# Pre-norm graph attention layer with masked softmax, output projection and residual

A Trainium2 kernel in raw Bass, and a series of changes to it. Each change is traced through the code, then its result is given.

The kernel normalises `x`, projects queries, keys and values for eight heads, and splits q and k into three bf16 parts, which are stacked in six matching slots along the partitions of `QS` and `KS`. The tensor engine scores each head twice: by target, so that the vector engine can find each masked row maximum, and by neighbour, with the negated maximum as extra contraction rows, so that the scalar engine's `Exp` output can feed the product with `V`. For the last eight tiles scored by neighbour the vector engine, not the tensor engine, adds the mask. The softmax sums come from the columns of ones in `V`; they are transposed, inverted, spread back over partitions and multiplied into `U` before the output projection. All eight PSUM banks are reused through the phases, and explicit semaphores order every handover between engines.

## The reference

~~~python
import numpy as np
import jax
import jax.numpy as jnp
def _softmax(x, axis=-1):
    return jax.nn.softmax(x, axis=axis)
def _gelu(x):
    return jax.nn.gelu(x, approximate=True)
def _silu(x):
    return jax.nn.silu(x)
def _sigmoid(x):
    return jax.nn.sigmoid(x)
def _layernorm(x, axis=-1, eps=1e-05):
    m = jnp.mean(x, axis=axis, keepdims=True)
    v = jnp.var(x, axis=axis, keepdims=True)
    return (x - m) / jnp.sqrt(v + eps)
def _scatter_add(tgt, idx, src, axis=0):
    return tgt.at[idx].add(src)
def _segment_sum(src, seg, n):
    return jax.ops.segment_sum(src, seg, n)
kernel_name = 'mk_adj_preln_d1_adj_r2_3db841'
def setup_inputs(seed: int=0):
    np.random.seed(seed)
    _w = jnp.asarray
    def _rec_inputs():
        import jax
        import jax.numpy as jnp
        _gk = jax.random.key(seed)
        x = -0.001547 + 1.001 * jax.random.normal(jax.random.fold_in(_gk, 1), (512, 128), jnp.float32)
        _a = jax.random.bernoulli(jax.random.fold_in(_gk, 2), 0.00390625, (512, 512))
        _a = jnp.logical_or(_a, jnp.swapaxes(_a, -1, -2))
        _a = jnp.logical_or(_a, jnp.eye(512, dtype=bool))
        adj = _a.astype(jnp.int32)
        return (x, adj)
    x, adj = _rec_inputs()
    def _L0_gnn_setup():
        import jax, jax.numpy as jnp
        import numpy as np
        BT, BN, D, H = (512, 512, 128, 8)
        DH = D // H
        key = jax.random.key(seed)
        ks = jax.random.split(key, 16)
        s = 1.0 / np.sqrt(D)
        return {'h_target': jax.random.normal(ks[0], (BT, D), jnp.float32), 'h_neigh': jax.random.normal(ks[1], (BN, D), jnp.float32), 'adjacency': jax.random.randint(ks[2], (BT, BN), 0, 2, jnp.int32), 'edge_types': jax.random.randint(ks[3], (BT, BN), 0, 2, jnp.int32), 'Wq': jax.random.normal(ks[4], (D, D), jnp.float32) * s, 'bq': jnp.zeros((D,), jnp.float32), 'Wk': jax.random.normal(ks[5], (D, D), jnp.float32) * s, 'bk': jnp.zeros((D,), jnp.float32), 'Wv': jax.random.normal(ks[6], (D, D), jnp.float32) * s, 'bv': jnp.zeros((D,), jnp.float32), 'Wo': jax.random.normal(ks[7], (D, D), jnp.float32) * s, 'bo': jnp.zeros((D,), jnp.float32), 'E': jax.random.normal(ks[8], (2, D), jnp.float32)}
    _L0_gnn_all = _L0_gnn_setup()
    _L0_gnn_in = {k: v for k, v in _L0_gnn_all.items() if k in ('h_neigh', 'Wq', 'bq', 'Wk', 'bk', 'Wv', 'bv', 'Wo', 'bo', 'E')}
    del _L0_gnn_all
    return {'x': x, 'adj': adj, 'L0_gnn_h_neigh': _L0_gnn_in['h_neigh'], 'L0_gnn_Wq': _L0_gnn_in['Wq'], 'L0_gnn_bq': _L0_gnn_in['bq'], 'L0_gnn_Wk': _L0_gnn_in['Wk'], 'L0_gnn_bk': _L0_gnn_in['bk'], 'L0_gnn_Wv': _L0_gnn_in['Wv'], 'L0_gnn_bv': _L0_gnn_in['bv'], 'L0_gnn_Wo': _L0_gnn_in['Wo'], 'L0_gnn_bo': _L0_gnn_in['bo'], 'L0_gnn_E': _L0_gnn_in['E']}
def reference(x, adj, L0_gnn_h_neigh, L0_gnn_Wq, L0_gnn_bq, L0_gnn_Wk, L0_gnn_bk, L0_gnn_Wv, L0_gnn_bv, L0_gnn_Wo, L0_gnn_bo, L0_gnn_E):
    import jax
    import jax.numpy as jnp
    def _L0_gnn_ref(h_target, h_neigh, adjacency, edge_types, Wq, bq, Wk, bk, Wv, bv, Wo, bo, E):
        import jax, jax.numpy as jnp
        import numpy as np
        BT, BN, D, H = (512, 512, 128, 8)
        DH = D // H
        Bt, d = h_target.shape
        Bn = h_neigh.shape[0]
        msg = h_neigh[None, :, :] + E[edge_types]
        q = (h_target @ Wq.T + bq).reshape(Bt, H, DH)
        k = (msg @ Wk.T + bk).reshape(Bt, Bn, H, DH)
        v = (msg @ Wv.T + bv).reshape(Bt, Bn, H, DH)
        scores = jnp.einsum('bhd,bnhd->bhn', q, k) / np.sqrt(DH).astype(np.float32)
        mask = adjacency[:, None, :] == 0
        scores = jnp.where(mask, jnp.float32(-1000000000.0), scores)
        attn = jax.nn.softmax(scores, axis=-1)
        attn = jnp.where(mask, jnp.float32(0.0), attn)
        out = jnp.einsum('bhn,bnhd->bhd', attn, v).reshape(Bt, d)
        return out @ Wo.T + bo
    h = jnp.maximum(_layernorm(x, axis=-1), 0.0)
    x = x + _L0_gnn_ref(h, L0_gnn_h_neigh, adj, adj, L0_gnn_Wq, L0_gnn_bq, L0_gnn_Wk, L0_gnn_bk, L0_gnn_Wv, L0_gnn_bv, L0_gnn_Wo, L0_gnn_bo, L0_gnn_E)
    return x
_drawn_inputs = setup_inputs
def setup_inputs(seed=0):
    import zlib
    import numpy as np
    out = dict(_drawn_inputs(seed))
    spreads = {'L0_gnn_bq': (0.0, 0.368),
     'L0_gnn_bk': (0.0, 0.8),
     'L0_gnn_bv': (0.0, 0.1),
     'L0_gnn_bo': (0.0, 0.1)}
    factors = {}
    for name, (base, spread) in spreads.items():
        noise = np.random.default_rng([zlib.crc32(name.encode()), seed]).standard_normal(out[name].shape)
        drawn = base * np.exp(spread * noise) if base else spread * noise
        out[name] = jnp.asarray(drawn.astype(out[name].dtype))
    for name, factor in factors.items():
        out[name] = (out[name] * factor).astype(out[name].dtype)
    return out
~~~

## The kernel

This version passes the check below.

~~~python
from contextlib import ExitStack
import concourse.bass as bass
from concourse import mybir
B, N, D, H = 512, 512, 128, 8
DH = D // H
P = 128
BT, NT = B // P, N // P
PARTS = 3
Q_SLOTS = (0, 1, 2, 0, 1, 0)
K_SLOTS = (2, 1, 0, 1, 0, 0)
Q_PLACES = (0, 1, 2)
K_PLACES = (2, 1, 0)
SLOT_RUNS = ((0, 3), (3, 2), (5, 1))
PICKED = 2
PAIR_ROWS = DH * len(Q_SLOTS)
MAX_ROWS = 2
STACK = PAIR_ROWS + MAX_ROWS
G = 2
HG = H // G
CT = P // HG
MASKED = -(2.0**30)
FLOOR = -(2.0**29)
TINY = 1e-30
EPS = 1e-5
A_BANKS = (0, 1, 7)
A_AHEAD = 8
B_BANKS = (2, 3, 4)
ACC_BANK, MAX_BANK, MISC_BANK = 5, 6, 7
PV_AT = H * NT - A_AHEAD
K_BANKS, Q_BANKS, HT_BANK, WARM_BANK, V_BANK = (0, 1), (2, 5), 3, 6, 7
PICK_BANKS = {"k": (4, 6), "q": (1, 3)}
POOL_TILE = 2
PIECES = ((0, 3), (3, BT - 3))
HALVES = 2
HB = B // HALVES
TAIL_ACC, TAIL_SUMS, TAIL_SPREAD, TAIL_OUT = (5, 0), (1, 6), (7, 2), (3, 4)
WARM_UP = 9
KEEP_WARM = 1
DVE_MASKED = H * NT - A_AHEAD
def gnn_kernel(nc, x_in, adj_b, adj_n, pack_k, pack_w, bias_rows, out):
    f32, bf16, i32 = mybir.dt.float32, mybir.dt.bfloat16, mybir.dt.int32
    ACT = mybir.ActivationFunctionType
    ALU = mybir.AluOpType
    ctx = ExitStack()
    with ctx:
        def sb(name, shape, dt=f32):
            return ctx.enter_context(nc.sbuf_tensor(name, shape, dt))
        def sem(name):
            return ctx.enter_context(nc.semaphore(name))
        part_dram = {
            "q": nc.dram_tensor("q_parts_dram", (PARTS, D, B), bf16, kind="Internal").ap(),
            "k": nc.dram_tensor("k_parts_dram", (PARTS, D, N), bf16, kind="Internal").ap(),
        }
        xt = sb("xt", [P, BT, D])
        xn = sb("xn", [P, BT, D])
        stats = sb("stats", [P, BT, 6])
        mean_var = sb("mean_var", [P, BT, 2])
        std = sb("std", [P, BT])
        rstd = sb("rstd", [P, BT])
        eps = sb("eps", [P, 1])
        warm = sb("warm", [P, 1])
        warm2 = sb("warm2", [P, 1])
        hT = sb("hT", [P, B])
        pk = sb("pk", [P, N + D + 4])
        hnT, wkT = pk[:, 0:N], pk[:, N:N + D]
        bq_col, bk_col, e1_col = (pk[:, N + D + i:N + D + i + 1] for i in range(3))
        pw = sb("pw", [P, 4 * D])
        wqT, wvT = pw[:, 0:D], pw[:, D:2 * D]
        brow = sb("brow", [P, 2 * D])
        bv_row, bo_row = brow[:, 0:D], brow[:, D:2 * D]
        msgT = sb("msgT", [P, N])
        parts = {"q": sb("q_parts", [P, PARTS, B], bf16), "k": sb("k_parts", [P, PARTS, N], bf16)}
        QS = sb("QS", [P, H, B], bf16)
        KS = sb("KS", [P, H, N], bf16)
        adj_b_sb = sb("adj_b_sb", [P, BT * N], i32)
        adj_n_sb = sb("adj_n_sb", [P, NT * B], i32)
        mask_b = sb("mask_b", [P, BT, N], bf16)
        mask_n = sb("mask_n", [P, NT, B], bf16)
        V = sb("V", [P, NT, H, CT])
        masked_scores = sb("masked_scores", [P, len(A_BANKS), N], bf16)
        masked_n = sb("masked_n", [P, H * NT - DVE_MASKED, B])
        row_max = sb("row_max", [P, H, BT])
        max_parts = sb("max_parts", [P, H, BT, MAX_ROWS], bf16)
        prob = sb("prob", [P, H, NT, B])
        ident = sb("ident", [P, P])
        ident16 = sb("ident16", [P, P], bf16)
        minus16 = sb("minus16", [P, P], bf16)
        warm_up = sb("warm_up", [P, 512], bf16)
        pick = {"q": sb("q_pick", [P, PARTS, PICKED, PAIR_ROWS], bf16),
                "k": sb("k_pick", [P, PARTS, PICKED, PAIR_ROWS], bf16)}
        pick_sum = sb("pick_sum", [P, HG])
        U = sb("U", [P, G, B])
        recip = sb("recip", [P, G, BT * HG])
        tiny = sb("tiny", [P, 1])
        ctxT = sb("ctxT", [P, G, B])
        resid = sb("resid", [P, BT, D])
        partial = sb("partial", [P, BT, D])
        y = sb("y", [P, BT, D])
        ps = ctx.enter_context(nc.psum_tensor("ps", [P, 8, 512], f32))
        x_loaded, pk_loaded, pw_loaded, rows_loaded = (
            sem("x_loaded"), sem("pk_loaded"), sem("pw_loaded"), sem("rows_loaded"))
        adj_b_loaded, adj_n_loaded = sem("adj_b_loaded"), sem("adj_n_loaded")
        part_written = {"q": sem("q_part_written"), "k": sem("k_part_written")}
        stacked = {"q": sem("q_stacked"), "k": sem("k_stacked")}
        stored = [sem(f"stored{i}") for i in range(HALVES)]
        eps_set, idents_zero, idents_ready, pick_ready, ones_ready = (
            sem("eps_set"), sem("idents_zero"), sem("idents_ready"), sem("pick_ready"), sem("ones_ready"))
        msg_ready, stats_ready, mean_ready, std_ready, rstd_ready, xn_ready = (
            sem("msg_ready"), sem("stats_ready"), sem("mean_ready"), sem("std_ready"), sem("rstd_ready"),
            sem("xn_ready"))
        xT_ready, hT_ready = sem("xT_ready"), sem("hT_ready")
        projected = {"q": sem("q_projected"), "k": sem("k_projected")}
        part_ready = {"q": sem("q_part_ready"), "k": sem("k_part_ready")}
        part_taken = {"q": sem("q_part_taken"), "k": sem("k_part_taken")}
        half_ready = {"q": sem("q_half_ready"), "k": sem("k_half_ready")}
        half_taken = {"q": sem("q_half_taken"), "k": sem("k_half_taken")}
        picked = {"q": sem("q_picked"), "k": sem("k_picked")}
        pick_placed = {"q": sem("q_pick_placed"), "k": sem("k_pick_placed")}
        warm_set, picks_zero, picks_set = sem("warm_set"), sem("picks_zero"), sem("picks_set")
        v_projected, v_ready = sem("v_projected"), sem("v_ready")
        mask_b_ready, mask_n_ready, mask_b_pool_ready, mask_n_pool_ready = (
            sem("mask_b_ready"), sem("mask_n_ready"), sem("mask_b_pool_ready"), sem("mask_n_pool_ready"))
        masked_ready = sem("masked_ready")
        scores_b, max_found, high_ready, max_split, max_turned, max_placed = (
            sem("scores_b"), sem("max_found"), sem("high_ready"), sem("max_split"), sem("max_turned"),
            sem("max_placed"))
        scores_n, exp_done, pv_done, u_ready = sem("scores_n"), sem("exp_done"), sem("pv_done"), sem("u_ready")
        sums_turned, tiny_ready, recip_ready, recip_spread, ctx_ready = (
            sem("sums_turned"), sem("tiny_ready"), sem("recip_ready"), sem("recip_spread"), sem("ctx_ready"))
        out_projected, resid_ready, partial_ready, y_ready = (
            sem("out_projected"), sem("resid_ready"), sem("partial_ready"), sem("y_ready"))
        block = ctx.enter_context(nc.Block())
        @block.sync
        def _(sp):
            sp.dma_start(xt[:, :, :], x_in).then_inc(x_loaded, 16)
            sp.dma_start(pw[:, :], pack_w).then_inc(pw_loaded, 16)
            for name in ("k", "q"):
                sp.wait_ge(part_ready[name], PARTS)
                sp.wait_ge(half_ready[name], PARTS)
                sp.dma_start(part_dram[name].rearrange("s f b -> f s b"), parts[name][:, :, :]).then_inc(
                    part_written[name], 16)
            for name, stack, slots, places in (("k", KS, K_SLOTS, K_PLACES), ("q", QS, Q_SLOTS, Q_PLACES)):
                sp.wait_ge(part_written[name], 16)
                rows = part_dram[name].rearrange("s (d h) b -> (s d) h b", h=H)
                for slot, length in SLOT_RUNS:
                    place = places[slots[slot]]
                    sp.dma_start(stack[DH * slot:DH * (slot + length), PICKED:H, :],
                                 rows[DH * place:DH * (place + length), PICKED:H, :]).then_inc(stacked[name], 16)
            sp.wait_ge(y_ready, 1)
            sp.dma_start(out[:, 0:PIECES[0][1] * D], y[:, 0:PIECES[0][1], :]).then_inc(stored[0], 16)
            sp.wait_ge(stored[0], 16)
        @block.gpsimd
        def _(pool):
            nc.gpsimd.memset(eps[:, :], EPS).then_inc(eps_set, 1)
            nc.gpsimd.memset(ident[:, :], 0.0)
            nc.gpsimd.memset(ident16[:, :], 0.0)
            nc.gpsimd.memset(minus16[:, :], 0.0)
            nc.gpsimd.memset(pick_sum[:, :], 0.0).then_inc(idents_zero, 1)
            pool.wait_ge(idents_zero, 1)
            for m, value in ((ident16, 1.0), (ident, 1.0), (minus16, -1.0)):
                nc.gpsimd.affine_select(out=m[:, :], in_=m[:, :], compare_op=ALU.not_equal, fill=value, base=0,
                                        pattern=[[-1, P]], channel_multiplier=1).then_inc(idents_ready, 1)
            nc.gpsimd.affine_select(out=pick_sum[:, :], in_=pick_sum[:, :], compare_op=ALU.not_equal, fill=1.0,
                                    base=-DH, pattern=[[-CT, HG]], channel_multiplier=1).then_inc(pick_ready, 1)
            nc.gpsimd.memset(V[:, :, :, :], 1.0).then_inc(ones_ready, 1)
            nc.gpsimd.memset(tiny[:, :], TINY).then_inc(tiny_ready, 1)
            pool.wait_ge(tiny_ready, 1)
            for j in range(HG):
                nc.gpsimd.memset(tiny[j * CT:j * CT + DH, :], 0.0).then_inc(tiny_ready, 1)
            pool.wait_ge(ones_ready, 1)
            nc.gpsimd.memset(KS[PAIR_ROWS:STACK, :, :], 1.0).then_inc(ones_ready, 1)
            pool.wait_ge(ones_ready, 2)
            pool.wait_ge(x_loaded, 16)
            pool.wait_ge(rows_loaded, 16)
            nc.gpsimd.tensor_tensor(resid[:, :, :], xt[:, :, :],
                                    bo_row.rearrange("p (t c) -> p t c", t=1).to_broadcast([P, BT, D]),
                                    ALU.add).then_inc(resid_ready, 1)
            pool.wait_ge(adj_b_loaded, 16)
            pool.wait_ge(resid_ready, 1)
            for t in range(POOL_TILE, BT):
                nc.gpsimd.tensor_scalar(mask_b[:, t, :], adj_b_sb[:, t * N:(t + 1) * N], 0.0, MASKED,
                                        ALU.is_equal, ALU.mult).then_inc(mask_b_pool_ready, 1)
            pool.wait_ge(adj_n_loaded, 16)
            for t in range(POOL_TILE, NT):
                nc.gpsimd.tensor_scalar(mask_n[:, t, :], adj_n_sb[:, t * B:(t + 1) * B], 0.0, MASKED,
                                        ALU.is_equal, ALU.mult).then_inc(mask_n_pool_ready, 1)
            for h in range(H):
                pool.wait_ge(max_found, (h + 1) * BT)
                nc.gpsimd.tensor_copy(max_parts[:, h, :, 0], row_max[:, h, :]).then_inc(high_ready, 1)
                pool.wait_ge(high_ready, h + 1)
                nc.gpsimd.tensor_tensor(max_parts[:, h, :, 1], row_max[:, h, :], max_parts[:, h, :, 0],
                                        ALU.subtract).then_inc(max_split, 1)
        @block.scalar
        def _(act):
            act.dma_start(pk[:, :], pack_k).then_inc(pk_loaded, 16)
            act.dma_start(brow[:, :], bias_rows.to_broadcast([P, 2 * D])).then_inc(rows_loaded, 16)
            act.dma_start(adj_b_sb[:, :], adj_b).then_inc(adj_b_loaded, 16)
            act.dma_start(adj_n_sb[:, :], adj_n).then_inc(adj_n_loaded, 16)
            act.wait_ge(eps_set, 1)
            nc.scalar.activation(warm[:, :], eps[:, :], ACT.Sqrt)
            def take_part(name, bank, bias, place, n):
                if n == 0:
                    act.wait_ge(projected[name], 1)
                else:
                    act.wait_ge(part_taken[name], n)
                nc.scalar.activation(parts[name][:, place, 0:HB], ps[:, bank, 0:HB], ACT.Identity,
                                     bias=bias).then_inc(part_ready[name], 1)
            def place_stack(name, stack, h):
                act.wait_ge(picked[name], h + 1)
                nc.scalar.activation(stack[0:PAIR_ROWS, h, :], ps[0:PAIR_ROWS, PICK_BANKS[name][h], :],
                                     ACT.Copy).then_inc(pick_placed[name], 1)
            act.wait_ge(mean_ready, 1)
            nc.scalar.activation(std[:, :], mean_var[:, :, 1], ACT.Sqrt, bias=eps[:, :]).then_inc(std_ready, 1)
            for n in range(PARTS):
                take_part("k", K_BANKS[0], bk_col, K_PLACES[n], n)
            for n in range(PARTS):
                take_part("q", Q_BANKS[0], bq_col, Q_PLACES[n], n)
                if n == 0:
                    place_stack("k", KS, 0)
            place_stack("q", QS, 0)
            place_stack("q", QS, 1)
            nc.scalar.activation(warm2[:, :], eps[:, :], ACT.Exp)
            def place_max(h):
                act.wait_ge(max_turned, h + 1)
                nc.scalar.activation(QS[PAIR_ROWS:STACK, h, :], ps[PAIR_ROWS:STACK, MAX_BANK, :],
                                     ACT.Copy).then_inc(max_placed, 1)
            place_max(0)
            for h in range(H):
                for t in range(NT):
                    k = h * NT + t
                    if k < DVE_MASKED:
                        act.wait_ge(scores_n, k + 1)
                        scores = ps[:, B_BANKS[k % len(B_BANKS)], :]
                    else:
                        act.wait_ge(masked_ready, k + 1 - DVE_MASKED)
                        scores = masked_n[:, k - DVE_MASKED, :]
                    nc.scalar.activation(prob[:, h, t, :], scores, ACT.Exp, scale=DH ** -0.5).then_inc(exp_done, 1)
                    if t == 1 and h + 1 < H:
                        place_max(h + 1)
                    if k == PV_AT + NT - 1:
                        act.wait_ge(pv_done, 1)
                        act.wait_ge(tiny_ready, 1 + HG)
                        nc.scalar.activation(U[:, 0, :], ps[:, ACC_BANK, :], ACT.Identity,
                                             bias=tiny[:, :]).then_inc(u_ready, 1)
            for i, (first, tiles) in enumerate(PIECES):
                act.wait_ge(pv_done, 2 + i)
                nc.scalar.activation(U[:, 1, first * P:(first + tiles) * P], ps[:, TAIL_ACC[i], 0:tiles * P],
                                     ACT.Identity, bias=tiny[:, :]).then_inc(u_ready, 1)
            act.wait_ge(y_ready, 2)
            act.dma_start(out[:, PIECES[1][0] * D:BT * D], y[:, PIECES[1][0]:BT, :]).then_inc(stored[1], 16)
            act.wait_ge(stored[1], 16)
        @block.vector
        def _(dve):
            nc.vector.memset(warm_up[:, :], 1.0).then_inc(warm_set, 1)
            nc.vector.memset(pick["q"][:, :, :, :], 0.0).then_inc(picks_zero, 1)
            nc.vector.memset(pick["k"][:, :, :, :], 0.0).then_inc(picks_zero, 1)
            dve.wait_ge(picks_zero, 2)
            dve.wait_ge(idents_ready, 1)
            by_head = ident16[:, :].rearrange("p (d h) -> p h d", h=H)
            for name, slots in (("q", Q_SLOTS), ("k", K_SLOTS)):
                for slot in range(len(slots)):
                    last = nc.vector.tensor_copy(
                        pick[name][:, slots[slot], :, DH * slot:DH * (slot + 1)], by_head[:, 0:PICKED, :])
            last.then_inc(picks_set, 1)
            dve.wait_ge(x_loaded, 16)
            for t in range(BT):
                last = nc.vector.bn_stats(stats[:, t, :], xt[:, t, :])
            last.then_inc(stats_ready, 1)
            dve.wait_ge(stats_ready, 1)
            for t in range(BT):
                last = nc.vector.bn_aggr(mean_var[:, t, :], stats[:, t, :])
            last.then_inc(mean_ready, 1)
            dve.wait_ge(pk_loaded, 16)
            nc.vector.tensor_scalar(msgT[:, :], hnT, e1_col, None, ALU.add).then_inc(msg_ready, 1)
            dve.wait_ge(std_ready, 1)
            nc.vector.reciprocal(rstd[:, :], std[:, :]).then_inc(rstd_ready, 1)
            dve.wait_ge(mean_ready, 1)
            dve.wait_ge(rstd_ready, 1)
            for t in range(BT):
                nc.vector.tensor_scalar(xn[:, t, :], xt[:, t, :], mean_var[:, t, 0:1], rstd[:, t:t + 1],
                                        ALU.subtract, ALU.mult).then_inc(xn_ready, 1)
            def take_part(name, bank, bias, place, n):
                if n == 0:
                    dve.wait_ge(projected[name], 2)
                else:
                    dve.wait_ge(half_taken[name], n)
                nc.vector.tensor_scalar(parts[name][:, place, HB:B], ps[:, bank, 0:HB], bias, None,
                                        ALU.add).then_inc(half_ready[name], 1)
            def place_v(t):
                nc.vector.tensor_tensor(
                    V[:, t, :, 0:DH], ps[:, V_BANK, t * D:(t + 1) * D].rearrange("p (h d) -> p h d", h=H),
                    bv_row.rearrange("p (h d) -> p h d", h=H), ALU.add).then_inc(v_ready, 1)
            take_part("k", K_BANKS[1], bk_col, K_PLACES[0], 0)
            dve.wait_ge(xT_ready, 1)
            nc.vector.tensor_scalar(hT[:, :], ps[:, HT_BANK, :], 0.0, None, ALU.max).then_inc(hT_ready, 1)
            take_part("k", K_BANKS[1], bk_col, K_PLACES[1], 1)
            dve.wait_ge(adj_b_loaded, 16)
            nc.vector.tensor_scalar(mask_b[:, 0:POOL_TILE, :],
                                    adj_b_sb[:, 0:POOL_TILE * N].rearrange("p (t n) -> p t n", n=N), 0.0, MASKED,
                                    ALU.is_equal, ALU.mult).then_inc(mask_b_ready, 1)
            take_part("k", K_BANKS[1], bk_col, K_PLACES[2], 2)
            dve.wait_ge(v_projected, 2)
            dve.wait_ge(ones_ready, 1)
            dve.wait_ge(rows_loaded, 16)
            for n in range(PARTS):
                take_part("q", Q_BANKS[1], bq_col, Q_PLACES[n], n)
                place_v(n)
            place_v(NT - 1)
            dve.wait_ge(picked["k"], PICKED)
            nc.vector.tensor_copy(KS[0:PAIR_ROWS, 1, :], ps[0:PAIR_ROWS, PICK_BANKS["k"][1], :]).then_inc(
                pick_placed["k"], 1)
            dve.wait_ge(adj_n_loaded, 16)
            nc.vector.tensor_scalar(mask_n[:, 0:POOL_TILE, :],
                                    adj_n_sb[:, 0:POOL_TILE * B].rearrange("p (t b) -> p t b", b=B), 0.0,
                                    MASKED, ALU.is_equal, ALU.mult).then_inc(mask_n_ready, 1)
            dve.wait_ge(mask_b_ready, 1)
            for h in range(H):
                for t in range(BT):
                    k = h * BT + t
                    if h == 0 and t >= POOL_TILE:
                        dve.wait_ge(mask_b_pool_ready, t + 1 - POOL_TILE)
                    dve.wait_ge(scores_b, k + 1)
                    nc.vector.tensor_tensor_reduce(
                        out=masked_scores[:, k % len(A_BANKS), :], in0=ps[:, A_BANKS[k % len(A_BANKS)], :], in1=mask_b[:, t, :],
                        scale=1.0, scalar=FLOOR, op0=ALU.add, op1=ALU.max,
                        accum_out=row_max[:, h, t:t + 1]).then_inc(max_found, 1)
            def invert_sums(step, bank, g, first, tiles):
                at = slice(first * HG, (first + tiles) * HG)
                dve.wait_ge(sums_turned, step + 1)
                nc.vector.reciprocal(recip[:, g, at], ps[:, bank, at]).then_inc(recip_ready, 1)
            def normalise(step, bank, g, first, tiles):
                at = slice(first * P, (first + tiles) * P)
                dve.wait_ge(recip_spread, step + 1)
                nc.vector.tensor_tensor(ctxT[:, g, at], ps[:, bank, at], U[:, g, at], ALU.mult).then_inc(ctx_ready, 1)
            def mask_scores(k):
                dve.wait_ge(scores_n, k + 1)
                nc.vector.tensor_tensor(masked_n[:, k - DVE_MASKED, :], ps[:, B_BANKS[k % len(B_BANKS)], :],
                                        mask_n[:, k % NT, :], ALU.add).then_inc(masked_ready, 1)
            for k in range(DVE_MASKED, H * NT - 1):
                mask_scores(k)
            invert_sums(0, MISC_BANK, 0, 0, BT)
            mask_scores(H * NT - 1)
            normalise(0, MISC_BANK, 0, 0, BT)
            invert_sums(1, TAIL_SUMS[0], 1, *PIECES[0])
            dve.wait_ge(out_projected, 1)
            dve.wait_ge(resid_ready, 1)
            nc.vector.tensor_tensor(partial[:, :, :], ps[:, MISC_BANK, :].rearrange("p (t c) -> p t c", t=BT),
                                    resid[:, :, :], ALU.add).then_inc(partial_ready, 1)
            def finish(i):
                tiles = slice(PIECES[i][0], sum(PIECES[i]))
                dve.wait_ge(out_projected, 2 + i)
                nc.vector.tensor_tensor(y[:, tiles, :],
                                        ps[:, TAIL_OUT[i], :].rearrange("p (t c) -> p t c", t=BT)[:, tiles, :],
                                        partial[:, tiles, :], ALU.add).then_inc(y_ready, 1)
            normalise(1, TAIL_SPREAD[0], 1, *PIECES[0])
            invert_sums(2, TAIL_SUMS[1], 1, *PIECES[1])
            dve.wait_ge(partial_ready, 1)
            finish(0)
            normalise(2, TAIL_SPREAD[1], 1, *PIECES[1])
            finish(1)
        @block.tensor
        def _(pe):
            pe.wait_ge(warm_set, 1)
            for _ in range(WARM_UP):
                nc.tensor.matmul(ps[:, WARM_BANK, :], warm_up[:, 0:P], warm_up[:, :], start=True, stop=True)
            pe.wait_ge(idents_ready, 3)
            def take_away(name, banks, place, n):
                for i, ready, taken in ((0, part_ready, part_taken), (1, half_ready, half_taken)):
                    pe.wait_ge(ready[name], n + 1)
                    nc.tensor.matmul(ps[:, banks[i], 0:HB], minus16[:, :],
                                     parts[name][:, place, i * HB:(i + 1) * HB], start=False, stop=n == PARTS - 2,
                                     skip_group_check=True).then_inc(taken[name], 1)
            def project(name, banks, weights, operand):
                for i in range(HALVES):
                    nc.tensor.matmul(ps[:, banks[i], 0:HB], weights, operand[:, i * HB:(i + 1) * HB], start=True,
                                     stop=False, skip_group_check=True).then_inc(projected[name], 1)
            def pick_heads(name, places, h, n):
                last = nc.tensor.matmul(ps[0:PAIR_ROWS, PICK_BANKS[name][h], :], pick[name][:, n, h, :],
                                        parts[name][:, places[n], :], start=n == 0, stop=n == PARTS - 1)
                if n == PARTS - 1:
                    last.then_inc(picked[name], 1)
            pe.wait_ge(msg_ready, 1)
            project("k", K_BANKS, wkT, msgT)
            for t in range(BT):
                pe.wait_ge(xn_ready, t + 1)
                last = nc.tensor.transpose(ps[:, HT_BANK, t * P:(t + 1) * P], xn[:, t, :], ident[:, :])
            last.then_inc(xT_ready, 1)
            pe.wait_ge(pw_loaded, 16)
            def project_v(tiles):
                for t in tiles:
                    last = nc.tensor.matmul(ps[:, V_BANK, t * D:(t + 1) * D], msgT[:, t * P:(t + 1) * P], wvT,
                                            start=True, stop=True)
                last.then_inc(v_projected, 1)
            project_v((0, 1))
            take_away("k", K_BANKS, K_PLACES[0], 0)
            project_v((2, 3))
            pe.wait_ge(hT_ready, 1)
            project("q", Q_BANKS, wqT, hT)
            take_away("k", K_BANKS, K_PLACES[1], 1)
            pe.wait_ge(picks_set, 1)
            pe.wait_ge(part_ready["k"], PARTS)
            pe.wait_ge(half_ready["k"], PARTS)
            for n in range(PARTS):
                pick_heads("k", K_PLACES, 0, n)
            take_away("q", Q_BANKS, Q_PLACES[0], 0)
            for n in range(PARTS):
                pick_heads("k", K_PLACES, 1, n)
            take_away("q", Q_BANKS, Q_PLACES[1], 1)
            pe.wait_ge(part_ready["q"], PARTS)
            pe.wait_ge(half_ready["q"], PARTS)
            for h in range(PICKED):
                for n in range(PARTS):
                    pick_heads("q", Q_PLACES, h, n)
            def score_by_target(h, t):
                k = h * BT + t
                if A_BANKS[k % len(A_BANKS)] == V_BANK:
                    pe.wait_ge(v_ready, NT)
                if k >= len(A_BANKS):
                    pe.wait_ge(max_found, k + 1 - len(A_BANKS))
                nc.tensor.matmul(ps[:, A_BANKS[k % len(A_BANKS)], :], QS[0:PAIR_ROWS, h, t * P:(t + 1) * P],
                                 KS[0:PAIR_ROWS, h, :], start=True, stop=True).then_inc(scores_b, 1)
            def turn_max(h):
                pe.wait_ge(max_split, h + 1)
                if h >= 1:
                    pe.wait_ge(max_placed, h)
                for t in range(BT):
                    last = nc.tensor.matmul(ps[PAIR_ROWS:STACK, MAX_BANK, t * P:(t + 1) * P], max_parts[:, h, t, :],
                                            minus16[:, :], start=True, stop=True)
                last.then_inc(max_turned, 1)
            def score_by_neighbour(h, t):
                k = h * NT + t
                bank = ps[:, B_BANKS[k % len(B_BANKS)], :]
                before = k - len(B_BANKS)
                if before >= DVE_MASKED:
                    pe.wait_ge(masked_ready, before + 1 - DVE_MASKED)
                elif before >= 0:
                    pe.wait_ge(exp_done, before + 1)
                if k < DVE_MASKED:
                    if k == 0:
                        pe.wait_ge(mask_n_ready, 1)
                    if POOL_TILE <= k < NT:
                        pe.wait_ge(mask_n_pool_ready, k + 1 - POOL_TILE)
                    nc.tensor.matmul(bank, ident16[:, :], mask_n[:, t, :], start=True, stop=False)
                if t == 0:
                    pe.wait_ge(max_placed, h + 1)
                nc.tensor.matmul(bank, KS[0:STACK, h, t * P:(t + 1) * P], QS[0:STACK, h, :], start=k >= DVE_MASKED,
                                 stop=True).then_inc(scores_n, 1)
            def first_product_with_v(t):
                pe.wait_ge(exp_done, (HG - 1) * NT + t + 1)
                for j in range(HG):
                    last = nc.tensor.matmul(ps[j * CT:(j + 1) * CT, ACC_BANK, :], V[:, t, j, :], prob[:, j, t, :],
                                            start=t == 0, stop=t == NT - 1, tile_position=(0, j * CT))
                if t == NT - 1:
                    last.then_inc(pv_done, 1)
            def last_product_with_v(i, t):
                pe.wait_ge(exp_done, (H - 1) * NT + t + 1)
                first, tiles = PIECES[i]
                for j in range(HG):
                    last = nc.tensor.matmul(ps[j * CT:(j + 1) * CT, TAIL_ACC[i], 0:tiles * P], V[:, t, HG + j, :],
                                            prob[:, HG + j, t, first * P:(first + tiles) * P], start=t == 0,
                                            stop=t == NT - 1, tile_position=(0, j * CT))
                if t == NT - 1:
                    last.then_inc(pv_done, 1)
            def turn_sums(step, bank, g, first, tiles):
                pe.wait_ge(u_ready, step + 1)
                for t in range(first, first + tiles):
                    last = nc.tensor.matmul(ps[:, bank, t * HG:(t + 1) * HG], U[:, g, t * P:(t + 1) * P],
                                            pick_sum[:, :], start=True, stop=True)
                last.then_inc(sums_turned, 1)
            def spread_recip(step, bank, g, first, tiles):
                pe.wait_ge(recip_ready, step + 1)
                for t in range(first, first + tiles):
                    for j in range(HG):
                        last = nc.tensor.matmul(
                            ps[j * CT:(j + 1) * CT, bank, t * P:(t + 1) * P],
                            recip[:, g, t * HG + j:t * HG + j + 1].to_broadcast([P, CT]), ident[:, :],
                            start=True, stop=True, tile_position=(0, j * CT))
                last.then_inc(recip_spread, 1)
            def project_out(step, bank, g, first, tiles):
                pe.wait_ge(ctx_ready, step + 1)
                for t in range(first, first + tiles):
                    last = nc.tensor.matmul(ps[:, bank, t * D:(t + 1) * D], ctxT[:, g, t * P:(t + 1) * P],
                                            pw[:, (2 + g) * D:(3 + g) * D], start=True, stop=True)
                last.then_inc(out_projected, 1)
            pe.wait_ge(pick_placed["k"], 1)
            pe.wait_ge(pick_placed["q"], 1)
            for k in range(A_AHEAD):
                if k == BT:
                    pe.wait_ge(pick_placed["k"], PICKED)
                    pe.wait_ge(pick_placed["q"], PICKED)
                score_by_target(k // BT, k % BT)
                if k == BT + 2:
                    turn_max(0)
                for _ in range(KEEP_WARM):
                    nc.tensor.matmul(ps[:, ACC_BANK, :], ident16[:, :], warm_up[:, :], start=True, stop=True)
            pe.wait_ge(ones_ready, 2)
            pe.wait_ge(pick_ready, 1)
            pe.wait_ge(v_ready, NT)
            for k in range((H - 1) * NT):
                if k + A_AHEAD == PICKED * BT:
                    pe.wait_ge(stacked["k"], 16 * len(SLOT_RUNS))
                    pe.wait_ge(stacked["q"], 16 * len(SLOT_RUNS))
                if k + A_AHEAD < H * BT:
                    score_by_target((k + A_AHEAD) // BT, (k + A_AHEAD) % BT)
                score_by_neighbour(k // NT, k % NT)
                if k % NT == NT - 2 and k // NT + 1 < H:
                    turn_max(k // NT + 1)
                if k >= PV_AT:
                    first_product_with_v(k - PV_AT)
            pe.wait_ge(max_found, H * BT)
            score_by_neighbour(H - 1, 0)
            score_by_neighbour(H - 1, 1)
            score_by_neighbour(H - 1, 2)
            turn_sums(0, MISC_BANK, 0, 0, BT)
            last_product_with_v(0, 0)
            score_by_neighbour(H - 1, 3)
            spread_recip(0, MISC_BANK, 0, 0, BT)
            last_product_with_v(0, 1)
            last_product_with_v(0, 2)
            last_product_with_v(0, 3)
            project_out(0, MISC_BANK, 0, 0, BT)
            last_product_with_v(1, 0)
            pe.wait_ge(max_placed, H)
            pe.wait_ge(exp_done, H * NT)
            turn_sums(1, TAIL_SUMS[0], 1, *PIECES[0])
            last_product_with_v(1, 1)
            last_product_with_v(1, 2)
            last_product_with_v(1, 3)
            pe.wait_ge(partial_ready, 1)
            spread_recip(1, TAIL_SPREAD[0], 1, *PIECES[0])
            turn_sums(2, TAIL_SUMS[1], 1, *PIECES[1])
            project_out(1, TAIL_OUT[0], 1, *PIECES[0])
            spread_recip(2, TAIL_SPREAD[1], 1, *PIECES[1])
            project_out(2, TAIL_OUT[1], 1, *PIECES[1])
def kernel(x, adj, L0_gnn_h_neigh, L0_gnn_Wq, L0_gnn_bq, L0_gnn_Wk, L0_gnn_bk, L0_gnn_Wv, L0_gnn_bv, L0_gnn_Wo,
           L0_gnn_bo, L0_gnn_E):
    import numpy as np
    import concourse.bacc as bacc
    from concourse.bass_utils import run_bass_kernel_spmd
    x, adj, hn = np.asarray(x), np.asarray(adj), np.asarray(L0_gnn_h_neigh)
    Wq, Wk, Wv, Wo = (np.asarray(w) for w in (L0_gnn_Wq, L0_gnn_Wk, L0_gnn_Wv, L0_gnn_Wo))
    bq, bk, bv, bo = (np.asarray(b) for b in (L0_gnn_bq, L0_gnn_bk, L0_gnn_bv, L0_gnn_bo))
    E = np.asarray(L0_gnn_E)
    def by_dim(w):
        return w.reshape(H, DH, -1).transpose(1, 0, 2).reshape(D, -1)
    wo = np.zeros((G, HG, CT, D), Wo.dtype)
    wo[:, :, :DH] = Wo.T.reshape(G, HG, DH, D)
    cols = [by_dim(bq), by_dim(bk), E[1][:, None], np.zeros((D, 1), E.dtype)]
    arrays = {
        "x_dram": x.reshape(P, BT * D),
        "adj_b_dram": adj.reshape(P, BT * N),
        "adj_n_dram": adj.reshape(P, BT, NT, P).transpose(3, 2, 1, 0).reshape(P, NT * B),
        "pack_k_dram": np.concatenate([hn.T, by_dim(Wk).T, *cols], axis=1),
        "pack_w_dram": np.concatenate([by_dim(Wq).T, Wv.T, *wo.reshape(G, P, D)], axis=1),
        "bias_rows_dram": np.concatenate([bv, bo])[None],
    }
    arrays = {n: np.ascontiguousarray(a) for n, a in arrays.items()}
    nc = bacc.Bacc("TRN2", target_bir_lowering=False, num_devices=1)
    args = [nc.dram_tensor(n, a.shape, mybir.dt.from_np(a.dtype), kind="ExternalInput").ap() for n, a in arrays.items()]
    out = nc.dram_tensor("out_dram", (P, BT * D), mybir.dt.float32, kind="ExternalOutput").ap()
    gnn_kernel(nc, *args, out)
    r = run_bass_kernel_spmd(nc, [arrays], core_ids=[0])
    return r.results[0]["out_dram"].reshape(B, D)
~~~

## The check

Each version is built for the chip and then run in the instruction-level simulator with its race detector on. The run must end, and the outputs must be finite and agree with the reference within bounds. A version can fail by a data race (a PSUM bank conflict among them), a semaphore race, a deadlock, NaN or inf, wrong values, a read of memory that it has not written, or a refusal by the build. The simulator fills memory that was never written with NaN and refuses most reads of bytes that still belong to an earlier tile.

## Change 1, to the kernel above

~~~diff
--- before.py
+++ after.py
@@ -30,10 +30,10 @@
 K_BANKS, Q_BANKS, HT_BANK, WARM_BANK, V_BANK = (0, 1), (2, 5), 3, 6, 7
 PICK_BANKS = {"k": (4, 6), "q": (1, 3)}
 POOL_TILE = 2
-PIECES = ((0, 3), (3, BT - 3))
+PIECES = ((0, 2), (2, BT - 2))
 HALVES = 2
 HB = B // HALVES
-TAIL_ACC, TAIL_SUMS, TAIL_SPREAD, TAIL_OUT = (5, 0), (1, 6), (7, 2), (3, 4)
+TAIL_ACC, TAIL_SUMS, TAIL_SPREAD, TAIL_OUT = (5, 0), (7, 6), (1, 2), (3, 4)
 WARM_UP = 9
 KEEP_WARM = 1
 DVE_MASKED = H * NT - A_AHEAD
@@ -94,7 +94,6 @@
         tiny = sb("tiny", [P, 1])
         ctxT = sb("ctxT", [P, G, B])
         resid = sb("resid", [P, BT, D])
-        partial = sb("partial", [P, BT, D])
         y = sb("y", [P, BT, D])
         ps = ctx.enter_context(nc.psum_tensor("ps", [P, 8, 512], f32))
         x_loaded, pk_loaded, pw_loaded, rows_loaded = (
@@ -127,8 +126,7 @@
         scores_n, exp_done, pv_done, u_ready = sem("scores_n"), sem("exp_done"), sem("pv_done"), sem("u_ready")
         sums_turned, tiny_ready, recip_ready, recip_spread, ctx_ready = (
             sem("sums_turned"), sem("tiny_ready"), sem("recip_ready"), sem("recip_spread"), sem("ctx_ready"))
-        out_projected, resid_ready, partial_ready, y_ready = (
-            sem("out_projected"), sem("resid_ready"), sem("partial_ready"), sem("y_ready"))
+        out_projected, resid_ready, y_ready = sem("out_projected"), sem("resid_ready"), sem("y_ready")
         block = ctx.enter_context(nc.Block())
         @block.sync
         def _(sp):
@@ -228,6 +226,11 @@
             for h in range(H):
                 for t in range(NT):
                     k = h * NT + t
+                    if k == PV_AT + NT - 1:
+                        act.wait_ge(pv_done, 1)
+                        act.wait_ge(tiny_ready, 1 + HG)
+                        nc.scalar.activation(U[:, 0, :], ps[:, ACC_BANK, :], ACT.Identity,
+                                             bias=tiny[:, :]).then_inc(u_ready, 1)
                     if k < DVE_MASKED:
                         act.wait_ge(scores_n, k + 1)
                         scores = ps[:, B_BANKS[k % len(B_BANKS)], :]
@@ -237,11 +240,6 @@
                     nc.scalar.activation(prob[:, h, t, :], scores, ACT.Exp, scale=DH ** -0.5).then_inc(exp_done, 1)
                     if t == 1 and h + 1 < H:
                         place_max(h + 1)
-                    if k == PV_AT + NT - 1:
-                        act.wait_ge(pv_done, 1)
-                        act.wait_ge(tiny_ready, 1 + HG)
-                        nc.scalar.activation(U[:, 0, :], ps[:, ACC_BANK, :], ACT.Identity,
-                                             bias=tiny[:, :]).then_inc(u_ready, 1)
             for i, (first, tiles) in enumerate(PIECES):
                 act.wait_ge(pv_done, 2 + i)
                 nc.scalar.activation(U[:, 1, first * P:(first + tiles) * P], ps[:, TAIL_ACC[i], 0:tiles * P],
@@ -342,21 +340,17 @@
             mask_scores(H * NT - 1)
             normalise(0, MISC_BANK, 0, 0, BT)
             invert_sums(1, TAIL_SUMS[0], 1, *PIECES[0])
-            dve.wait_ge(out_projected, 1)
-            dve.wait_ge(resid_ready, 1)
-            nc.vector.tensor_tensor(partial[:, :, :], ps[:, MISC_BANK, :].rearrange("p (t c) -> p t c", t=BT),
-                                    resid[:, :, :], ALU.add).then_inc(partial_ready, 1)
             def finish(i):
                 tiles = slice(PIECES[i][0], sum(PIECES[i]))
-                dve.wait_ge(out_projected, 2 + i)
+                dve.wait_ge(resid_ready, 1)
+                dve.wait_ge(out_projected, 1 + i)
                 nc.vector.tensor_tensor(y[:, tiles, :],
                                         ps[:, TAIL_OUT[i], :].rearrange("p (t c) -> p t c", t=BT)[:, tiles, :],
-                                        partial[:, tiles, :], ALU.add).then_inc(y_ready, 1)
+                                        resid[:, tiles, :], ALU.add).then_inc(y_ready, 1)
             normalise(1, TAIL_SPREAD[0], 1, *PIECES[0])
             invert_sums(2, TAIL_SUMS[1], 1, *PIECES[1])
-            dve.wait_ge(partial_ready, 1)
+            normalise(2, TAIL_SPREAD[1], 1, *PIECES[1])
             finish(0)
-            normalise(2, TAIL_SPREAD[1], 1, *PIECES[1])
             finish(1)
         @block.tensor
         def _(pe):
@@ -476,12 +470,15 @@
                             recip[:, g, t * HG + j:t * HG + j + 1].to_broadcast([P, CT]), ident[:, :],
                             start=True, stop=True, tile_position=(0, j * CT))
                 last.then_inc(recip_spread, 1)
-            def project_out(step, bank, g, first, tiles):
-                pe.wait_ge(ctx_ready, step + 1)
+            def project_out(i, g):
+                pe.wait_ge(ctx_ready, 1 if g == 0 else 2 + i)
+                first, tiles = PIECES[i]
                 for t in range(first, first + tiles):
-                    last = nc.tensor.matmul(ps[:, bank, t * D:(t + 1) * D], ctxT[:, g, t * P:(t + 1) * P],
-                                            pw[:, (2 + g) * D:(3 + g) * D], start=True, stop=True)
-                last.then_inc(out_projected, 1)
+                    last = nc.tensor.matmul(ps[:, TAIL_OUT[i], t * D:(t + 1) * D], ctxT[:, g, t * P:(t + 1) * P],
+                                            pw[:, (2 + g) * D:(3 + g) * D], start=g == 0 and t == first, stop=g == G - 1,
+                                            skip_group_check=True)
+                if g == G - 1:
+                    last.then_inc(out_projected, 1)
             pe.wait_ge(pick_placed["k"], 1)
             pe.wait_ge(pick_placed["q"], 1)
             for k in range(A_AHEAD):
@@ -518,20 +515,20 @@
             last_product_with_v(0, 1)
             last_product_with_v(0, 2)
             last_product_with_v(0, 3)
-            project_out(0, MISC_BANK, 0, 0, BT)
-            last_product_with_v(1, 0)
             pe.wait_ge(max_placed, H)
             pe.wait_ge(exp_done, H * NT)
+            project_out(0, 0)
+            project_out(1, 0)
+            last_product_with_v(1, 0)
             turn_sums(1, TAIL_SUMS[0], 1, *PIECES[0])
             last_product_with_v(1, 1)
             last_product_with_v(1, 2)
             last_product_with_v(1, 3)
-            pe.wait_ge(partial_ready, 1)
             spread_recip(1, TAIL_SPREAD[0], 1, *PIECES[0])
             turn_sums(2, TAIL_SUMS[1], 1, *PIECES[1])
-            project_out(1, TAIL_OUT[0], 1, *PIECES[0])
             spread_recip(2, TAIL_SPREAD[1], 1, *PIECES[1])
-            project_out(2, TAIL_OUT[1], 1, *PIECES[1])
+            project_out(0, 1)
+            project_out(1, 1)
 def kernel(x, adj, L0_gnn_h_neigh, L0_gnn_Wq, L0_gnn_bq, L0_gnn_Wk, L0_gnn_bk, L0_gnn_Wv, L0_gnn_bv, L0_gnn_Wo,
            L0_gnn_bo, L0_gnn_E):
     import numpy as np
~~~

The change drops `partial`, accumulates both head groups' output projections in the `TAIL_OUT` banks, evens out `PIECES`, reassigns tail banks, and moves the `U[:, 0, :]` activation ahead of an `Exp`. Two things are to be checked: whether `start` in `project_out` lets every column tile's second product add to its first, and whether every reassigned bank's last reader has finished before `project_out`, `turn_sums` or `spread_recip` writes it.

`PIECES` puts tiles 0 and 1 in `TAIL_OUT[0]`, bank 3, and tiles 2 and 3 in bank 4. The condition `start=g == 0 and t == first` is true for tiles 0 and 2 only. The Trainium skill's page "PSUM — Partial Sum Buffer" states that a first matmul clears the written-bits of its whole bank in the quadrants it writes, and that later matmuls overwrite where a bit is clear and add where it is set. Tiles 1 and 3 therefore overwrite old scores, and all `g == 1` products add. The matmuls issued between use banks 0, 7, 1, 6 and 2.

Banks 2, 3 and 4 were last read by `mask_scores`. The last `Exp` waits for `masked_ready` 8, and the tensor engine waits for `exp_done` 32 before `project_out(0, 0)`. Bank 1 is covered by `max_found` 32, bank 6 by `max_placed` 8, and bank 7 by `ctx_ready` 1 from `normalise(0, ...)`.

The moved activation waits for `pv_done` 1. The latest waits ahead of its producer are `exp_done` 24, `max_placed` 7, `max_split` 8 and `masked_ready` 1, and none of them needs `Exp` 27.

Verdict: it passes the check.

Result: the version passed the check.

## Change 2, on top of change 1

~~~diff
--- before.py
+++ after.py
@@ -30,7 +30,7 @@
 K_BANKS, Q_BANKS, HT_BANK, WARM_BANK, V_BANK = (0, 1), (2, 5), 3, 6, 7
 PICK_BANKS = {"k": (4, 6), "q": (1, 3)}
 POOL_TILE = 2
-PIECES = ((0, 2), (2, BT - 2))
+PIECES = ((0, 3), (3, BT - 3))
 HALVES = 2
 HB = B // HALVES
 TAIL_ACC, TAIL_SUMS, TAIL_SPREAD, TAIL_OUT = (5, 0), (7, 6), (1, 2), (3, 4)
@@ -349,8 +349,8 @@
                                         resid[:, tiles, :], ALU.add).then_inc(y_ready, 1)
             normalise(1, TAIL_SPREAD[0], 1, *PIECES[0])
             invert_sums(2, TAIL_SUMS[1], 1, *PIECES[1])
+            finish(0)
             normalise(2, TAIL_SPREAD[1], 1, *PIECES[1])
-            finish(0)
             finish(1)
         @block.tensor
         def _(pe):
@@ -475,7 +475,7 @@
                 first, tiles = PIECES[i]
                 for t in range(first, first + tiles):
                     last = nc.tensor.matmul(ps[:, TAIL_OUT[i], t * D:(t + 1) * D], ctxT[:, g, t * P:(t + 1) * P],
-                                            pw[:, (2 + g) * D:(3 + g) * D], start=g == 0 and t == first, stop=g == G - 1,
+                                            pw[:, (2 + g) * D:(3 + g) * D], start=g == 0, stop=g == G - 1,
                                             skip_group_check=True)
                 if g == G - 1:
                     last.then_inc(out_projected, 1)
@@ -526,8 +526,8 @@
             last_product_with_v(1, 3)
             spread_recip(1, TAIL_SPREAD[0], 1, *PIECES[0])
             turn_sums(2, TAIL_SUMS[1], 1, *PIECES[1])
+            project_out(0, 1)
             spread_recip(2, TAIL_SPREAD[1], 1, *PIECES[1])
-            project_out(0, 1)
             project_out(1, 1)
 def kernel(x, adj, L0_gnn_h_neigh, L0_gnn_Wq, L0_gnn_bq, L0_gnn_Wk, L0_gnn_bk, L0_gnn_Wv, L0_gnn_bv, L0_gnn_Wo,
            L0_gnn_bo, L0_gnn_E):
~~~

The change splits `PIECES` into three tiles and one, sets `start` on every first-group matmul in `project_out`, and runs the first piece's last projection and `finish(0)` earlier. Two things are to be checked: whether each tile's first-group product in `TAIL_OUT` is kept and added to by the second group, and whether the reordered waits on `ctx_ready`, `recip_ready` and `out_projected` can all be met.

`PIECES` now puts tiles 0, 1 and 2 in bank 3 and tile 3 in bank 4. `project_out(0, 0)` issues three matmuls into bank 3, at columns 0, 128 and 256, each with `start=g == 0` true. The Trainium skill's page "PSUM — Partial Sum Buffer" states that a first matmul clears the written-bits of its whole bank in the quadrants it writes, leaving the data. Tile 1 therefore clears tile 0's bits, and tile 2 clears those of tile 1. Only tile 2 leaves bank 3 with its bits set.

`project_out(0, 1)` then runs with `start` false. Tiles 0 and 1 meet clear bits, so heads 4 to 7 overwrite the product of heads 0 to 3; tile 2 adds. Tile 3 is alone in bank 4 and also adds. `finish(0)` reads tiles 0 and 1 with half the heads missing and adds `resid`.

The waits can all be met: `project_out(0, 1)` needs `ctx_ready` 2 from `normalise(1, ...)`, `finish(0)` needs the `out_projected` 1 that this gives, and the last `spread_recip` needs `recip_ready` 3, given ahead of `finish(0)`. The kernel ends, with wrong rows in the output.

Verdict: it gives wrong values.

Result: the version gave wrong values.

~~~text
output 0 (512, 128): relative error 3.424e-01 (under 2e-2 is asked for); farthest at (173, 69): -0.495221346616745 for 2.809844493865967
~~~

## Change 3, on top of change 1

~~~diff
--- before.py
+++ after.py
@@ -30,10 +30,10 @@
 K_BANKS, Q_BANKS, HT_BANK, WARM_BANK, V_BANK = (0, 1), (2, 5), 3, 6, 7
 PICK_BANKS = {"k": (4, 6), "q": (1, 3)}
 POOL_TILE = 2
-PIECES = ((0, 2), (2, BT - 2))
+PIECES = ((0, 3), (3, BT - 3))
 HALVES = 2
 HB = B // HALVES
-TAIL_ACC, TAIL_SUMS, TAIL_SPREAD, TAIL_OUT = (5, 0), (7, 6), (1, 2), (3, 4)
+TAIL_ACC, TAIL_SUMS, TAIL_SPREAD, TAIL_OUT = (5, 0), (1, 6), (7, 2), (3, 4)
 WARM_UP = 9
 KEEP_WARM = 1
 DVE_MASKED = H * NT - A_AHEAD
~~~

The change splits `PIECES` into three tiles and one, and exchanges banks 7 and 1 between `TAIL_SUMS[0]` and `TAIL_SPREAD[0]`. Two things are to be checked: whether banks 1 and 7 have no outstanding reader when `turn_sums` and `spread_recip` write them, and whether the uneven pieces cover the same tiles of `U`, `recip`, `ctxT` and `y` on every engine and in both stores.

`turn_sums(1, ...)` now writes bank 1, last used as `A_BANKS[1]` for target score 31. The vector engine's `tensor_tensor_reduce` on it gives the thirty-second `max_found`, and the tensor engine waits for `max_found` 32 right after its main loop. `spread_recip(1, ...)` now writes bank 7, last read by `normalise(0, ...)`. That instruction gives `ctx_ready` 1, for which `project_out(0, 0)` has already waited, earlier in the tensor program. `invert_sums(1, ...)` and `normalise(1, ...)` take their banks from the same two constants.

The first piece is now columns 0 to 383. `last_product_with_v` fills 384 columns of bank 5 and 128 of bank 0, and the scalar engine copies them to `U[:, 1, 0:384]` and `U[:, 1, 384:512]`. The sums occupy columns 0 to 11 and 12 to 15 in `turn_sums`, `invert_sums` and `spread_recip` alike. `normalise` multiplies the matching columns, and `project_out` and `finish` walk tiles 0 to 2 and tile 3. Only tiles 0 and 3 set `start`, one per `TAIL_OUT` bank, so the second group adds throughout. The stores take `y[:, 0:3, :]` after `y_ready` 1 and `y[:, 3:4, :]` after `y_ready` 2.

Verdict: it passes the check.

Result: the version passed the check.
